# A change to a kernel

A Trainium2 kernel in raw Bass. Each change is traced through the code before it is run; then its result is given, and at the end why.

## The kernel

This version passes the check below.

~~~python
from contextlib import ExitStack
import concourse.bass as bass
import numpy as np
from concourse import mybir
ALU = mybir.AluOpType
ACT = mybir.ActivationFunctionType
F32 = mybir.dt.float32
F32R = mybir.dt.float32r
I32 = mybir.dt.int32
P = 128
FIELDS, DIM = 40, 64
DUOS = FIELDS // 2
BLOCK = 512
SUB = BLOCK // P
CHUNK = 8
HALF = CHUNK // 2
W_SLOTS = 5
W_AHEAD = TAIL = 2
STACK_DUOS = 4
ROW_SLOTS = 10
U_SLOTS = 3
PROD_SLOTS = 8
LOOK = 3
LOOK_FIRST = [1] * 8 + [2] * 12
LOW_LAG = 1
VECTOR_LOWS = 12
EARLY = 3
TILES = [(i, m) for i in range(FIELDS - 2, -1, -1) for m in range(DUOS - 1, (i + 1) // 2 - 1, -1)]
NT = len(TILES)
GROUP = 8
GROUPS = NT // GROUP
PAIRS2 = NT // 2
CHUNKS = NT // CHUNK
K_GROUPS = 64 // GROUP
ZK = -(-NT // 64)
Z_LAST = NT - 64 * (ZK - 1)
DENSE_ROW = 96
FIRST_TILE = {i: min(t for t, (f, _) in enumerate(TILES) if f == i) for i in range(FIELDS - 1)}
LAST_TILE = {i: max(t for t, (f, _) in enumerate(TILES) if f == i) for i in range(FIELDS - 1)}
def pair_index(i, j):
    return i * (2 * FIELDS - i - 1) // 2 + j - i - 1
def z_place(t):
    k, r = divmod(t, 64)
    strips = 4 if k < ZK - 1 else 3
    return k, r % strips, 2 * (r // strips)
def duo_tiles_before(n):
    return n * n
def w1_rows(n_dense):
    rows = np.zeros((P, ZK), np.int32)
    for t, (i, m) in enumerate(TILES):
        k, strip, r = z_place(t)
        for par in range(2):
            j = 2 * m + par
            if j > i:
                rows[32 * strip + r + par, k] = pair_index(i, j)
    n_pairs = FIELDS * (FIELDS - 1) // 2
    rows[DENSE_ROW:DENSE_ROW + n_dense, ZK - 1] = n_pairs + np.arange(n_dense)
    return rows
def chunk_segments(c):
    out, t = [], CHUNK * c
    while t < CHUNK * (c + 1):
        i = TILES[t][0]
        n = min(LAST_TILE[i] + 1, (t // HALF + 1) * HALF) - t
        m_low = TILES[t + n - 1][1]
        out.append((t - CHUNK * c, i, m_low, n))
        t += n
    return out
def weight_place(t):
    c = t // CHUNK
    for pos, i, m_low, n in chunk_segments(c):
        if pos <= t - CHUNK * c < pos + n:
            return c % W_SLOTS, pos + TILES[t][1] - m_low
    raise AssertionError
WEIGHTS_AT = {}
for _c in range(CHUNKS):
    WEIGHTS_AT.setdefault(max(0, _c - W_SLOTS + 1), []).append(_c)
_dmas = [len(chunk_segments(c)) for c in range(CHUNKS)]
for _c in range(CHUNKS):
    for _pos, _i, _m, _n in chunk_segments(_c):
        if _i == 0 and _m == 0:
            _dmas[_c] += 1
RAW_DMAS = [sum(_dmas[c % 2:c + 1:2]) for c in range(CHUNKS)]
def duos_at(first):
    at = {}
    for n in range(EARLY, DUOS):
        look = LOOK if not first else LOOK_FIRST[n]
        g = max(0, duo_tiles_before(n) // GROUP - look)
        if n >= STACK_DUOS:
            g = max(g, (duo_tiles_before(n - STACK_DUOS + 1) - 1) // GROUP + 1)
        assert g <= duo_tiles_before(n) // GROUP
        at.setdefault(g, []).append(n)
    return at
LOW_AT = {}
for _n in range(VECTOR_LOWS, DUOS):
    _k = min(max(_n + 1, 4 + duo_tiles_before(_n) // 12), _n + ROW_SLOTS - 1)
    LOW_AT.setdefault(_k, []).append(_n)
GATHERS_AT = {6: [10], 7: [11], 8: [12], 9: [13], 10: [14], 11: [15], 12: [16, 17], 13: [18, 19],
              14: [0, 1], 15: [2, 3], 16: [4, 5], 17: [6], 18: [7], 19: [8, 9]}
def order_of_period(first=False, last=False):
    mlp_at = {0: ("l1", 0, -1), 2: ("l1", 1, -1), 3: ("l1", 2, -1), 4: ("l1", 3, -1),
              5: ("l2", 0, -1), 6: ("l2", 1, -1), 8: ("l3", 0, -1)}
    g1, g2 = GROUPS - 2, GROUPS - 1
    if first:
        out = [("duo", 0, 0), ("duo", 1, 0), ("duo", 2, 0)]
    else:
        out = [("duo", 0, 0), ("main", g1, -1), ("duo", 1, 0), ("sum", g1 - 1, -1), ("duo", 2, 0),
               ("main", g2, -1), ("sum", g1, -1), ("sum", g2, -1)]
    if last:
        return [ev for ev in out if ev[0] != "duo"] + [mlp_at[k] for k in sorted(mlp_at)]
    for g in range(GROUPS - TAIL):
        duos = [("duo", n, 0) for n in duos_at(first).get(g, [])]
        out += duos[:1] + [("main", g, 0)] + duos[1:]
        if not first and g in mlp_at:
            out.append(mlp_at[g])
        if g:
            out.append(("sum", g - 1, 0))
        if g == GROUPS - 10:
            out.append(("dense", 0, 0))
    return out
def is_first(b):
    return isinstance(b, int) and b == 0
def fields_of(n):
    m = DUOS - 1 - n
    return [f for f in (2 * m + 1, 2 * m) if f < FIELDS - 1]
def lows_at(order):
    at = {}
    for k, (what, n, _) in enumerate(order):
        if what == "duo":
            _, g, before = next(ev for ev in order[k:] if ev[0] == "main")
            pair = LOW_LAG
            if not before:
                pair = max(0, min(pair, (duo_tiles_before(n) - GROUP * g) // 2 - 1))
            at.setdefault((g, before, pair), []).append(n)
    return at
def turn_uses(order):
    events = [ev for ev in order if ev[0] in ("duo", "l1", "l2", "l3", "dense")]
    return {ev: u for u, ev in enumerate(events)}
def dlrm_tower(nc, dense_ctx, ids, tables, W_top1, b_top1, W_top2, b_top2, W_top3, W_pair,
               w1_row_ids, out):
    BATCH, N_DENSE = dense_ctx.shape
    H1, H2 = W_top2.shape
    M1, M2 = H1 // P, H2 // P
    NB = BATCH // BLOCK
    NS = BATCH // P
    assert M1 == 4 and M2 == 2 and GROUPS * GROUP == NT and CHUNKS * CHUNK == NT
    order_first, order_later, order_last = (order_of_period(first=True), order_of_period(),
                                            order_of_period(last=True))
    uses_first, uses_later, uses_last = map(turn_uses, (order_first, order_later, order_last))
    n_first, n_later = len(uses_first), len(uses_later)
    def moves(b, n):
        of_slot = [len(fields_of(k)) for k in range(n % STACK_DUOS, DUOS, STACK_DUOS)]
        return 2 * 16 * (sum(of_slot) * b + sum(of_slot[:n // STACK_DUOS + 1]))
    def mlp_bank(use):
        return u_ps[:, use, :] if use < 2 * U_SLOTS else turn_ps
    def turns_before(b):
        return 0 if is_first(b) else b * n_later + (n_first - n_later)
    with ExitStack() as ctx:
        def sb(name, shape, dt=F32):
            return ctx.enter_context(nc.sbuf_tensor(name, shape, dt))
        def psum(name, shape):
            return ctx.enter_context(nc.psum_tensor(name, shape, F32))
        def sem(name):
            return ctx.enter_context(nc.semaphore(name))
        u_ps = psum("u_ps", [P, 2 * U_SLOTS, BLOCK])
        z_ps = psum("z_ps", [P, BLOCK])
        turn_ps = psum("turn_ps", [P, BLOCK])
        rows = sb("rows", [P, ROW_SLOTS, SUB, P])
        x_exact = sb("x_exact", [P, DUOS, BLOCK])
        x_stack = sb("x_stack", [P, 2 * STACK_DUOS, 2, BLOCK], F32R)
        w_ring = sb("w_ring", [P, W_SLOTS, CHUNK * P], F32R)
        raw_or_h1 = sb("raw_or_h1", [P, 4, BLOCK])
        prod = sb("prod", [P, PROD_SLOTS, 2, BLOCK])
        z_sb = sb("z_sb", [P, ZK, BLOCK])
        h2_sb = sb("h2_sb", [P, M2, BLOCK])
        y_row = sb("y_row", [P, BLOCK])
        w1_sb = sb("w1_sb", [P, ZK, H1])
        w2_sb = sb("w2_sb", [P, M1, H2])
        w3_sb = sb("w3_sb", [P, M2])
        b1_sb = sb("b1_sb", [P, M1])
        b2_sb = sb("b2_sb", [P, M2])
        ident = sb("ident", [P, P])
        ones_both = sb("ones_both", [P, 62])
        ones_odd = sb("ones_odd", [P, 62])
        dense_all = sb("dense_all", [P, NS, N_DENSE])
        dense_blk = sb("dense_blk", [P, SUB, N_DENSE])
        ids_all = sb("ids_all", [P, NS, FIELDS], I32)
        ids_blk = [sb(f"ids_blk{h}", [P, SUB, FIELDS // 2], I32) for h in range(2)]
        w1_ids = sb("w1_ids", [P, ZK], I32)
        raw, split_hi, split_lo = raw_or_h1[:, 0:2], raw_or_h1[:, 2].bitcast(F32R), raw_or_h1[:, 3].bitcast(F32R)
        h1_sb = raw_or_h1
        w_split = nc.dram_tensor("w_split", (CHUNKS, P, CHUNK * P), F32, kind="Internal").ap()
        ids_in = sem("ids_in")
        w1_ids_in = sem("w1_ids_in")
        dense_in = sem("dense_in")
        mlp_in = sem("mlp_in")
        w1_in = sem("w1_in")
        rows_in = [sem(f"rows_in{s}") for s in range(ROW_SLOTS)]
        raw_in = [sem(f"raw_in{s}") for s in range(2)]
        w_in = [sem(f"w_in{s}") for s in range(W_SLOTS)]
        w_stored = sem("w_stored")
        ids_copied = sem("ids_copied")
        rows_free = sem("rows_free")
        ident_zero = sem("ident_zero")
        ident_done = sem("ident_done")
        ones_zero = sem("ones_zero")
        ones_done = sem("ones_done")
        whi_done = sem("whi_done")
        wlo_done = sem("wlo_done")
        hi_done = sem("hi_done")
        lo_done = sem("lo_done")
        lo_odd_done = sem("lo_odd_done")
        dense_copied = sem("dense_copied")
        stacked = [sem(f"stacked{s}") for s in range(STACK_DUOS)]
        turned = sem("turned")
        turn_read = sem("turn_read")
        mains_done = sem("mains_done")
        prods_done = sem("prods_done")
        sums_done = sem("sums_done")
        z_read = sem("z_read")
        y_done = sem("y_done")
        y_out = sem("y_out")
        block = ctx.enter_context(nc.Block())
        @block.sync
        def _(sp):
            sp.dma_start(ids_all[:], ids.rearrange("(s p) f -> p s f", p=P)).then_inc(ids_in, 16)
            def load_raw(c):
                for pos, i, m_low, n in chunk_segments(c):
                    half, at = divmod(pos, HALF)
                    dst = raw[half * DIM:(half + 1) * DIM, c % 2, at * P:(at + n) * P].rearrange(
                        "d (q e) -> d q e", e=DIM)
                    first, skip = 2 * m_low, 0
                    if first == i == 0:
                        sp.dma_start(dst[:, 0], W_pair[0]).then_inc(raw_in[c % 2], 16)
                        first, skip = 1, 1
                    lo = pair_index(i, first)
                    sp.dma_start(dst[:, skip:], W_pair[lo:lo + 2 * n - skip].rearrange(
                        "q d e -> d q e")).then_inc(raw_in[c % 2], 16)
            def load_small():
                sp.dma_start(w2_sb[:], W_top2.rearrange("(k p) n -> p k n", p=P)).then_inc(mlp_in, 16)
                sp.dma_start(w3_sb[:], W_top3.rearrange("(k p) o -> p (k o)", p=P),
                             allow_slow_non_contiguous=True).then_inc(mlp_in, 16)
                sp.dma_start(b1_sb[:], b_top1.rearrange("(m p) -> p m", p=P),
                             allow_slow_non_contiguous=True).then_inc(mlp_in, 16)
                sp.dma_start(b2_sb[:], b_top2.rearrange("(m p) -> p m", p=P),
                             allow_slow_non_contiguous=True).then_inc(mlp_in, 16)
                sp.dma_start(w1_ids[:], w1_row_ids).then_inc(w1_ids_in, 16)
                sp.dma_start(dense_all[:], dense_ctx.rearrange("(s p) f -> p s f", p=P)).then_inc(dense_in, 16)
            def store_chunk(c):
                sp.wait_ge(wlo_done, c + 1)
                for half in range(2):
                    own, cols = slice(half * DIM, (half + 1) * DIM), slice(half * HALF * P, (half + 1) * HALF * P)
                    sp.dma_start(w_split[c, 0:DIM, cols], split_hi[own].bitcast(F32)).then_inc(w_stored, 16)
                    sp.dma_start(w_split[c, DIM:P, cols], split_lo[own].bitcast(F32)).then_inc(w_stored, 16)
                if c + 2 < CHUNKS:
                    load_raw(c + 2)
            def load_first(c):
                sp.wait_ge(w_stored, 64 * (c + 1))
                if c >= W_SLOTS:
                    sp.wait_ge(mains_done, CHUNK * (c + 1 - W_SLOTS))
                sp.dma_start(w_ring[:, c % W_SLOTS, :].bitcast(F32), w_split[c]).then_inc(w_in[c % W_SLOTS], 16)
            def load_chunk(b, c):
                sp.wait_ge(mains_done, NT * b + CHUNK * (c + 1 - W_SLOTS))
                sp.dma_start(w_ring[:, c % W_SLOTS, :].bitcast(F32), w_split[c]).then_inc(w_in[c % W_SLOTS], 16)
            def move_across(b, n):
                def move(f, to_stack, from_stack):
                    own, other = (slice(0, DIM), slice(DIM, P)) if f % 2 == 0 else (slice(DIM, P), slice(0, DIM))
                    x = x_stack[:, 2 * (n % STACK_DUOS) + f % 2]
                    sp.dma_start(x[other, to_stack, :].bitcast(F32), x[own, from_stack, :].bitcast(F32)).then_inc(
                        stacked[n % STACK_DUOS], 16)
                sp.wait_ge(hi_done, DUOS * b + n + 1)
                for f in fields_of(n):
                    move(f, 1 - f % 2, f % 2)
                sp.wait_ge(lo_done, DUOS * b + n + 1)
                move(fields_of(n)[-1], 0, 1)
                if n >= 1:
                    sp.wait_ge(lo_odd_done, (DUOS - 1) * b + n)
                    move(fields_of(n)[0], 1, 0)
            def run_period(b, order):
                for what, n, before in order:
                    c = n + W_AHEAD
                    if what == "duo":
                        move_across(b, n)
                    elif what == "main" and is_first(b):
                        for split in WEIGHTS_AT.get(n + 1, []):
                            store_chunk(split)
                        if n + W_SLOTS - 1 < CHUNKS:
                            load_first(n + W_SLOTS - 1)
                    elif what == "main" and c < CHUNKS:
                        load_chunk(b + before, c)
                    elif what == "main" and order is not order_last:
                        load_chunk(b, c - CHUNKS)
            load_raw(0)
            load_raw(1)
            load_small()
            for c in WEIGHTS_AT[0]:
                store_chunk(c)
                if c >= 1:
                    load_first(c - 1)
            run_period(0, order_first)
            sp.wait_ge(w_stored, 64 * CHUNKS)
            with sp.Fori(1, NB) as b:
                run_period(b, order_later)
        @block.gpsimd
        def _(pool):
            nc.gpsimd.memset(ident[:], 0.0).then_inc(ident_zero, 1)
            pool.wait_ge(ident_zero, 1)
            nc.gpsimd.affine_select(out=ident[:], in_=ident[:], compare_op=ALU.not_equal, fill=1.0,
                                    base=0, pattern=[[-1, P]], channel_multiplier=1).then_inc(ident_done, 1)
            def copy_ids(b, half):
                nc.gpsimd.tensor_copy(
                    ids_blk[half][:],
                    ids_all[:, bass.ds(b * SUB, SUB), (1 - half) * FIELDS // 2:(2 - half) * FIELDS // 2],
                ).then_inc(ids_copied, 1)
                pool.wait_ge(ids_copied, 2 * b + half + 1)
            def gather(n, par):
                half = n // ROW_SLOTS
                f = 2 * (DUOS - 1 - n) + par
                at = f - (1 - half) * FIELDS // 2
                for s in range(SUB):
                    nc.gpsimd.indirect_dma_start(
                        rows[:, n % ROW_SLOTS, s, par * DIM:(par + 1) * DIM], None, tables[f],
                        bass.IndirectOffsetOnAxis(ap=ids_blk[half][:, s, at:at + 1], axis=0),
                    ).then_inc(rows_in[n % ROW_SLOTS], 16)
            def low_half(b, n):
                pool.wait_ge(hi_done, DUOS * b + n + 1)
                x = x_stack[0:DIM, 2 * (n % STACK_DUOS)]
                nc.gpsimd.tensor_tensor(x[:, 1, :], x_exact[0:DIM, n, :], x[:, 0, :].bitcast(F32),
                                        ALU.subtract).then_inc(lo_done, 1)
            def gather_duo(b, n, uses_before, uses, between=()):
                half = n // ROW_SLOTS
                if n % ROW_SLOTS == 0:
                    if not is_first(b):
                        for s in range(ROW_SLOTS):
                            pool.wait_ge(rows_in[s], 2 * SUB * 16 * (2 * b + half - 1))
                    copy_ids(b, half)
                if half == 1:
                    pool.wait_ge(turned, turns_before(b) + uses["duo", n - ROW_SLOTS, 0] + 1)
                elif not is_first(b):
                    pool.wait_ge(turned, turns_before(b - 1) + uses_before["duo", n + ROW_SLOTS, 0] + 1)
                pool.sem_inc(rows_free, 1)
                gather(n, 1)
                for low in between:
                    if low == VECTOR_LOWS:
                        pool.wait_ge(lo_done, VECTOR_LOWS)
                    low_half(0, low)
                gather(n, 0)
            pool.wait_ge(ids_in, 16)
            for k in range(DUOS + ROW_SLOTS):
                if k < DUOS:
                    gather_duo(0, k, None, uses_first, LOW_AT.get(k, []))
                else:
                    gather_duo(1, k - DUOS, uses_first, None, LOW_AT.get(k, []))
                if k == DUOS + 1:
                    pool.wait_ge(w1_ids_in, 16)
                    for t in range(ZK):
                        nc.gpsimd.indirect_dma_start(
                            w1_sb[:, t, :], None, W_top1,
                            bass.IndirectOffsetOnAxis(ap=w1_ids[:, t:t + 1], axis=0)).then_inc(w1_in, 16)
            with pool.Fori(1, NB - 1) as b:
                for n in range(DUOS):
                    low_half(b, n)
                    for k in GATHERS_AT.get(n, []):
                        if k >= ROW_SLOTS:
                            gather_duo(b, k, uses_later, uses_later)
                        else:
                            gather_duo(b + 1, k, uses_later, uses_later)
            for n in range(DUOS):
                low_half(NB - 1, n)
                for k in GATHERS_AT.get(n, []):
                    if k >= ROW_SLOTS:
                        gather_duo(NB - 1, k, uses_later, uses_later)
        @block.tensor
        def _(pe):
            def turn_bank(b, use):
                if not (is_first(b) and use == 0):
                    pe.wait_ge(turn_read, turns_before(b) + use)
                return turn_ps
            def duo(b, n, use):
                bank = turn_bank(b, use)
                pe.wait_ge(rows_in[n % ROW_SLOTS], 2 * SUB * 16 * (2 * b + n // ROW_SLOTS + 1))
                for s in range(SUB):
                    op = pe.transpose(bank[:, s * P:(s + 1) * P], rows[:, n % ROW_SLOTS, s, :], ident[:])
                op.then_inc(turned, 1)
            def main(b, g):
                for t in range(GROUP * g, GROUP * g + GROUP):
                    i, m = TILES[t]
                    c = t // CHUNK
                    q = t // 2
                    if t % CHUNK == 0:
                        pe.wait_ge(w_in[c % W_SLOTS], b * (16 * CHUNKS // W_SLOTS) + 16 * (c // W_SLOTS + 1))
                    n = DUOS - 1 - i // 2
                    if t == duo_tiles_before(n):
                        pe.wait_ge(hi_done, DUOS * b + n + 1)
                        pe.wait_ge(lo_done, DUOS * b + n + 1)
                        if n >= 1:
                            pe.wait_ge(lo_odd_done, (DUOS - 1) * b + n)
                        pe.wait_ge(stacked[n % STACK_DUOS], moves(b, n))
                    if t % 2 == 0 and q >= U_SLOTS:
                        pe.wait_ge(prods_done, PAIRS2 * b + q - U_SLOTS + 1)
                    elif t % 2 == 0 and not is_first(b):
                        held = max(h for h in range(PAIRS2) if h % U_SLOTS == q)
                        pe.wait_ge(prods_done, PAIRS2 * b + held - PAIRS2 + 1)
                    slot, pos = weight_place(t)
                    w = w_ring[:, slot, pos * P:(pos + 1) * P]
                    x = x_stack[:, 2 * (n % STACK_DUOS) + i % 2]
                    u = u_ps[:, 2 * (q % U_SLOTS) + t % 2, :]
                    pe.matmul(u, w, x[:, 0, :], start=True, stop=False)
                    pe.matmul(u, w, x[:, 1, :], start=False, stop=True).then_inc(mains_done, 1)
            def sums(b, g):
                for t in range(GROUP * g, GROUP * g + GROUP):
                    i, m = TILES[t]
                    k, strip, row = z_place(t)
                    if t % 2 == 0:
                        pe.wait_ge(prods_done, PAIRS2 * b + t // 2 + 1)
                    if t == 64 * k and not (is_first(b) and k == 0):
                        pe.wait_ge(z_read, ZK * b + k)
                    ones = ones_odd if i == 2 * m else ones_both
                    strips = 4 if k < ZK - 1 else 3
                    r = t - 64 * k
                    tiles = 64 if k < ZK - 1 else Z_LAST
                    op = pe.matmul(z_ps[32 * strip:32 * strip + 32, :], ones[:, 30 - row:62 - row],
                                   prod[:, t // 2 % PROD_SLOTS, t % 2, :],
                                   start=(r < strips), stop=(r >= tiles - strips))
                op.then_inc(sums_done, 1)
            def mlp(b, ev, use):
                if b is not NB:
                    bank = turn_bank(b, use)
                else:
                    bank = mlp_bank(use)
                    if ev in (("l2", 0, -1), ("l3", 0, -1)):
                        pe.wait_ge(turn_read, turns_before(b) + use)
                if ev[0] == "l1":
                    if ev[1] == 0:
                        pe.wait_ge(w1_in, 16 * ZK)
                        pe.wait_ge(mlp_in, 64)
                    cols = slice(ev[1] * P, (ev[1] + 1) * P)
                    for k in range(ZK):
                        if ev[1] == 0 and k in (0, ZK - 1):
                            pe.wait_ge(z_read, ZK * (b - 1) + (ZK - 1 if k == 0 else ZK))
                        op = pe.matmul(bank[:], w1_sb[:, k, cols], z_sb[:, k, :], start=(k == 0), stop=(k == ZK - 1))
                elif ev[0] == "l2":
                    cols = slice(ev[1] * P, (ev[1] + 1) * P)
                    for k in range(M1):
                        op = pe.matmul(bank[:], w2_sb[:, k, cols], h1_sb[:, k, :], start=(k == 0), stop=(k == M1 - 1))
                else:
                    for k in range(M2):
                        op = pe.matmul(bank[0:1, :], w3_sb[:, k:k + 1], h2_sb[:, k, :],
                                       start=(k == 0), stop=(k == M2 - 1))
                op.then_inc(turned, 1)
            def dense(b, use):
                bank = turn_bank(b, use)
                pe.wait_ge(dense_copied, b + 1)
                for s in range(SUB):
                    op = pe.transpose(bank[0:N_DENSE, s * P:(s + 1) * P], dense_blk[:, s, :], ident[:])
                op.then_inc(turned, 1)
            def run_period(b, order, uses):
                for ev in order:
                    what, n, before = ev
                    if what == "duo":
                        duo(b, n, uses[ev])
                    elif what == "main":
                        main(b + before, n)
                    elif what == "sum":
                        sums(b + before, n)
                    elif what == "dense":
                        dense(b, uses[ev])
                    elif what in ("l1", "l2", "l3"):
                        mlp(b, ev, uses[ev])
            pe.wait_ge(ident_done, 1)
            pe.wait_ge(ones_done, 1)
            run_period(0, order_first, uses_first)
            with pe.Fori(1, NB) as b:
                run_period(b, order_later, uses_later)
            run_period(NB, order_last, uses_last)
        @block.vector
        def _(dve):
            nc.vector.memset(ones_both[:], 0.0)
            nc.vector.memset(z_sb[DENSE_ROW:P, ZK - 1, :], 0.0).then_inc(ones_zero, 1)
            nc.vector.memset(ones_odd[:], 0.0).then_inc(ones_zero, 1)
            dve.wait_ge(ones_zero, 2)
            nc.vector.memset(ones_both[0:DIM, 30:31], 1.0)
            nc.vector.memset(ones_both[DIM:P, 31:32], 1.0)
            nc.vector.memset(ones_odd[DIM:P, 31:32], 1.0).then_inc(ones_done, 1)
            def weight_low(c):
                dve.wait_ge(whi_done, c + 1)
                nc.vector.tensor_tensor(split_lo, raw[:, c % 2], split_hi.bitcast(F32),
                                        ALU.subtract).then_inc(wlo_done, 1)
            def low_half_even(n):
                dve.wait_ge(hi_done, n + 1)
                x = x_stack[0:DIM, 2 * (n % STACK_DUOS)]
                nc.vector.tensor_tensor(x[:, 1, :], x_exact[0:DIM, n, :], x[:, 0, :].bitcast(F32),
                                        ALU.subtract).then_inc(lo_done, 1)
            def low_half_odd(b, n):
                dve.wait_ge(hi_done, DUOS * b + n + 1)
                x = x_stack[DIM:P, 2 * (n % STACK_DUOS) + 1]
                nc.vector.tensor_tensor(x[:, 0, :], x_exact[DIM:P, n, :], x[:, 1, :].bitcast(F32),
                                        ALU.subtract).then_inc(lo_odd_done, 1)
            def products(b, q, x_ready):
                t = 2 * q
                for tt in (t, t + 1):
                    n = DUOS - 1 - TILES[tt][1]
                    if TILES[tt][0] == 2 * TILES[tt][1]:
                        dve.wait_ge(turn_read, x_ready(n))
                dve.wait_ge(mains_done, NT * b + t + 2)
                if not (is_first(b) and q < PROD_SLOTS):
                    dve.wait_ge(sums_done, GROUPS * b + (t - 2 * PROD_SLOTS) // GROUP + 1)
                n0, n1 = (DUOS - 1 - TILES[tt][1] for tt in (t, t + 1))
                bank = 2 * (q % U_SLOTS)
                if n1 == n0 + 1:
                    op = nc.vector.tensor_tensor(prod[:, q % PROD_SLOTS], u_ps[:, bank:bank + 2, :],
                                                 x_exact[:, n0:n0 + 2, :], ALU.mult)
                else:
                    nc.vector.tensor_tensor(prod[:, q % PROD_SLOTS, 0], u_ps[:, bank, :], x_exact[:, n0, :], ALU.mult)
                    op = nc.vector.tensor_tensor(prod[:, q % PROD_SLOTS, 1], u_ps[:, bank + 1, :],
                                                 x_exact[:, n1, :], ALU.mult)
                op.then_inc(prods_done, 1)
            def run_period(b, order, uses):
                lows = lows_at(order)
                for what, n, before in order:
                    def x_ready(duo):
                        return turns_before(b) + (uses["duo", duo, 0] + 1 if not before else 0)
                    if what == "main":
                        for pair in range(GROUP // 2):
                            for duo in lows.get((n, before, pair), []):
                                if is_first(b) and duo < VECTOR_LOWS:
                                    low_half_even(duo)
                                if duo >= 1:
                                    low_half_odd(b, duo)
                            products(b + before, GROUP // 2 * n + pair, x_ready)
                        if is_first(b):
                            for c in WEIGHTS_AT.get(n + 1, []):
                                weight_low(c)
            for c in WEIGHTS_AT[0]:
                weight_low(c)
            run_period(0, order_first, uses_first)
            with dve.Fori(1, NB) as b:
                run_period(b, order_later, uses_later)
            run_period(NB, order_last, uses_last)
        @block.scalar
        def _(act):
            def weight_high(c):
                act.wait_ge(raw_in[c % 2], 16 * RAW_DMAS[c])
                if c >= 1:
                    act.wait_ge(w_stored, 64 * c)
                nc.scalar.copy(split_hi, raw[:, c % 2]).then_inc(whi_done, 1)
            def turn_bank(b, use):
                act.wait_ge(turned, turns_before(b) + use + 1)
                return turn_ps
            def duo(b, n, use):
                first = is_first(b)
                bank = turn_bank(b, use)
                if not first:
                    t = FIRST_TILE[0] + n
                    act.wait_ge(prods_done, PAIRS2 * (b - 1) + t // 2 + 1)
                nc.scalar.copy(x_exact[:, n, :], bank[:]).then_inc(turn_read, 1)
                if n >= STACK_DUOS:
                    act.wait_ge(mains_done, NT * b + duo_tiles_before(n - STACK_DUOS + 1))
                elif not first:
                    held = max(h for h in range(DUOS) if h % STACK_DUOS == n)
                    act.wait_ge(mains_done, NT * (b - 1) + duo_tiles_before(held + 1))
                act.wait_ge(turn_read, turns_before(b) + use + 1)
                for f in fields_of(n):
                    at, hi = (slice(0, DIM), 0) if f % 2 == 0 else (slice(DIM, P), 1)
                    x = x_stack[:, 2 * (n % STACK_DUOS) + f % 2]
                    op = nc.scalar.copy(x[at, hi, :], x_exact[at, n, :])
                op.then_inc(hi_done, 1)
            def move_z(b, k):
                act.wait_ge(sums_done, GROUPS * b + min(K_GROUPS * (k + 1), GROUPS))
                rows_used = P if k < ZK - 1 else DENSE_ROW
                nc.scalar.copy(z_sb[0:rows_used, k, :], z_ps[0:rows_used, :]).then_inc(z_read, 1)
            def mlp(b, ev, use):
                bank = turn_bank(b, use) if b is not NB else mlp_bank(use)
                if b is NB:
                    act.wait_ge(turned, turns_before(b) + use + 1)
                if ev[0] == "l1":
                    if ev[1] == 0:
                        act.wait_ge(w_stored, 64 * CHUNKS)
                    nc.scalar.activation(h1_sb[:, ev[1], :], bank[:], ACT.Relu,
                                         bias=b1_sb[:, ev[1]:ev[1] + 1]).then_inc(turn_read, 1)
                elif ev[0] == "l2":
                    nc.scalar.activation(h2_sb[:, ev[1], :], bank[:], ACT.Relu,
                                         bias=b2_sb[:, ev[1]:ev[1] + 1]).then_inc(turn_read, 1)
                else:
                    nc.scalar.copy(y_row[0:1, :], bank[0:1, :]).then_inc(turn_read, 1)
                    act.wait_ge(turn_read, turns_before(b) + use + 1)
                    act.dma_start(out.rearrange("n o -> o n")[:, bass.ds((b - 1) * BLOCK, BLOCK)],
                                  y_row[0:1, :]).then_inc(y_out, 16)
            def dense(b, use):
                bank = turn_bank(b, use)
                if not is_first(b):
                    act.wait_ge(y_out, 16 * b)
                nc.scalar.copy(z_sb[DENSE_ROW:DENSE_ROW + N_DENSE, ZK - 1, :], bank[0:N_DENSE]).then_inc(turn_read, 1)
            def copy_dense(b):
                if not is_first(b):
                    act.wait_ge(turned, turns_before(b))
                nc.scalar.copy(dense_blk[:], dense_all[:, bass.ds(b * SUB, SUB), :]).then_inc(dense_copied, 1)
            def run_period(b, order, uses):
                for ev in order:
                    what, n, before = ev
                    if what == "duo":
                        duo(b, n, uses[ev])
                    elif what == "main":
                        if is_first(b):
                            for c in WEIGHTS_AT.get(n + 1, []):
                                weight_high(c)
                        if n == 6:
                            copy_dense(b)
                    elif what == "sum":
                        if n % K_GROUPS == K_GROUPS - 1 or n == GROUPS - 1:
                            move_z(b + before, n // K_GROUPS)
                    elif what == "dense":
                        dense(b, uses[ev])
                    else:
                        mlp(b, ev, uses[ev])
            for c in WEIGHTS_AT[0]:
                weight_high(c)
            act.wait_ge(dense_in, 16)
            act.wait_ge(mlp_in, 64)
            act.wait_ge(ones_zero, 2)
            run_period(0, order_first, uses_first)
            with act.Fori(1, NB) as b:
                run_period(b, order_later, uses_later)
            run_period(NB, order_last, uses_last)
            act.wait_ge(y_out, 16 * NB)
def kernel(**inputs):
    import concourse.bacc as bacc
    from concourse.bass_utils import run_bass_kernel_spmd
    nc = bacc.Bacc("TRN2", target_bir_lowering=False, num_devices=1)
    arrays = {}
    def dram(name, a):
        arrays[name] = np.ascontiguousarray(a)
        return nc.dram_tensor(name, a.shape, mybir.dt.from_np(arrays[name].dtype), kind="ExternalInput").ap()
    args = {k: dram("in_" + k, np.asarray(v)) for k, v in inputs.items()}
    tables = [args[f"tbl_{f}"] for f in range(FIELDS)]
    rows = dram("w1_row_ids", w1_rows(args["dense_ctx"].shape[1]))
    out = nc.dram_tensor("out_y", (args["dense_ctx"].shape[0], 1), F32, kind="ExternalOutput").ap()
    dlrm_tower(nc, args["dense_ctx"], args["ids"], tables, args["W_top1"], args["b_top1"], args["W_top2"],
               args["b_top2"], args["W_top3"], args["L0_rec_W"], rows, out)
    r = run_bass_kernel_spmd(nc, [arrays], core_ids=[0])
    return r.results[0]["out_y"]
~~~

## The check

Each version is built for the chip and then run in the instruction-level simulator with its race detector on. The run must end, and the outputs must be finite and agree with the reference within bounds. A version can fail by a data race, a semaphore race, a deadlock, NaN or inf, wrong values, a read of memory that it has not written, or a refusal by the build. The simulator fills memory that was never written with NaN and refuses most reads of bytes that still belong to an earlier tile.

## Change 1, to the kernel above

~~~diff
--- before.py
+++ after.py
@@ -15,6 +15,8 @@
 CHUNK = 8
 HALF = CHUNK // 2
 W_SLOTS = 5
+RAW_SLOTS = 4
+SPLIT_SLOTS = 2
 W_AHEAD = TAIL = 2
 STACK_DUOS = 4
 ROW_SLOTS = 10
@@ -71,15 +73,14 @@
         if pos <= t - CHUNK * c < pos + n:
             return c % W_SLOTS, pos + TILES[t][1] - m_low
     raise AssertionError
-WEIGHTS_AT = {}
-for _c in range(CHUNKS):
-    WEIGHTS_AT.setdefault(max(0, _c - W_SLOTS + 1), []).append(_c)
+WEIGHTS_AT = {g: [g + W_SLOTS - 1] for g in range(1, CHUNKS - W_SLOTS + 1)}
+FIRST_WEIGHTS = W_SLOTS - 3
 _dmas = [len(chunk_segments(c)) for c in range(CHUNKS)]
 for _c in range(CHUNKS):
     for _pos, _i, _m, _n in chunk_segments(_c):
         if _i == 0 and _m == 0:
             _dmas[_c] += 1
-RAW_DMAS = [sum(_dmas[c % 2:c + 1:2]) for c in range(CHUNKS)]
+RAW_DMAS = [sum(_dmas[c % RAW_SLOTS:c + 1:RAW_SLOTS]) for c in range(CHUNKS)]
 def duos_at(first):
     at = {}
     for n in range(EARLY, DUOS):
@@ -142,6 +143,7 @@
     M1, M2 = H1 // P, H2 // P
     NB = BATCH // BLOCK
     NS = BATCH // P
+    assert CHUNKS % SPLIT_SLOTS == 0
     assert M1 == 4 and M2 == 2 and GROUPS * GROUP == NT and CHUNKS * CHUNK == NT
     order_first, order_later, order_last = (order_of_period(first=True), order_of_period(),
                                             order_of_period(last=True))
@@ -169,6 +171,8 @@
         x_stack = sb("x_stack", [P, 2 * STACK_DUOS, 2, BLOCK], F32R)
         w_ring = sb("w_ring", [P, W_SLOTS, CHUNK * P], F32R)
         raw_or_h1 = sb("raw_or_h1", [P, 4, BLOCK])
+        split_hi = sb("split_hi", [P, SPLIT_SLOTS, BLOCK], F32R)
+        split_lo = sb("split_lo", [P, SPLIT_SLOTS, BLOCK], F32R)
         prod = sb("prod", [P, PROD_SLOTS, 2, BLOCK])
         z_sb = sb("z_sb", [P, ZK, BLOCK])
         h2_sb = sb("h2_sb", [P, M2, BLOCK])
@@ -186,7 +190,7 @@
         ids_all = sb("ids_all", [P, NS, FIELDS], I32)
         ids_blk = [sb(f"ids_blk{h}", [P, SUB, FIELDS // 2], I32) for h in range(2)]
         w1_ids = sb("w1_ids", [P, ZK], I32)
-        raw, split_hi, split_lo = raw_or_h1[:, 0:2], raw_or_h1[:, 2].bitcast(F32R), raw_or_h1[:, 3].bitcast(F32R)
+        raw = raw_or_h1
         h1_sb = raw_or_h1
         w_split = nc.dram_tensor("w_split", (CHUNKS, P, CHUNK * P), F32, kind="Internal").ap()
         ids_in = sem("ids_in")
@@ -195,9 +199,9 @@
         mlp_in = sem("mlp_in")
         w1_in = sem("w1_in")
         rows_in = [sem(f"rows_in{s}") for s in range(ROW_SLOTS)]
-        raw_in = [sem(f"raw_in{s}") for s in range(2)]
+        raw_in = [sem(f"raw_in{s}") for s in range(RAW_SLOTS)]
         w_in = [sem(f"w_in{s}") for s in range(W_SLOTS)]
-        w_stored = sem("w_stored")
+        w_stored = [sem(f"w_stored{s}") for s in range(SPLIT_SLOTS)]
         ids_copied = sem("ids_copied")
         rows_free = sem("rows_free")
         ident_zero = sem("ident_zero")
@@ -226,15 +230,15 @@
             def load_raw(c):
                 for pos, i, m_low, n in chunk_segments(c):
                     half, at = divmod(pos, HALF)
-                    dst = raw[half * DIM:(half + 1) * DIM, c % 2, at * P:(at + n) * P].rearrange(
+                    dst = raw[half * DIM:(half + 1) * DIM, c % RAW_SLOTS, at * P:(at + n) * P].rearrange(
                         "d (q e) -> d q e", e=DIM)
                     first, skip = 2 * m_low, 0
                     if first == i == 0:
-                        sp.dma_start(dst[:, 0], W_pair[0]).then_inc(raw_in[c % 2], 16)
+                        sp.dma_start(dst[:, 0], W_pair[0]).then_inc(raw_in[c % RAW_SLOTS], 16)
                         first, skip = 1, 1
                     lo = pair_index(i, first)
                     sp.dma_start(dst[:, skip:], W_pair[lo:lo + 2 * n - skip].rearrange(
-                        "q d e -> d q e")).then_inc(raw_in[c % 2], 16)
+                        "q d e -> d q e")).then_inc(raw_in[c % RAW_SLOTS], 16)
             def load_small():
                 sp.dma_start(w2_sb[:], W_top2.rearrange("(k p) n -> p k n", p=P)).then_inc(mlp_in, 16)
                 sp.dma_start(w3_sb[:], W_top3.rearrange("(k p) o -> p (k o)", p=P),
@@ -249,12 +253,14 @@
                 sp.wait_ge(wlo_done, c + 1)
                 for half in range(2):
                     own, cols = slice(half * DIM, (half + 1) * DIM), slice(half * HALF * P, (half + 1) * HALF * P)
-                    sp.dma_start(w_split[c, 0:DIM, cols], split_hi[own].bitcast(F32)).then_inc(w_stored, 16)
-                    sp.dma_start(w_split[c, DIM:P, cols], split_lo[own].bitcast(F32)).then_inc(w_stored, 16)
-                if c + 2 < CHUNKS:
-                    load_raw(c + 2)
+                    sp.dma_start(w_split[c, 0:DIM, cols], split_hi[own, c % SPLIT_SLOTS].bitcast(F32)).then_inc(
+                        w_stored[c % SPLIT_SLOTS], 16)
+                    sp.dma_start(w_split[c, DIM:P, cols], split_lo[own, c % SPLIT_SLOTS].bitcast(F32)).then_inc(
+                        w_stored[c % SPLIT_SLOTS], 16)
+                if c + RAW_SLOTS < CHUNKS:
+                    load_raw(c + RAW_SLOTS)
             def load_first(c):
-                sp.wait_ge(w_stored, 64 * (c + 1))
+                sp.wait_ge(w_stored[c % SPLIT_SLOTS], 64 * (c // SPLIT_SLOTS + 1))
                 if c >= W_SLOTS:
                     sp.wait_ge(mains_done, CHUNK * (c + 1 - W_SLOTS))
                 sp.dma_start(w_ring[:, c % W_SLOTS, :].bitcast(F32), w_split[c]).then_inc(w_in[c % W_SLOTS], 16)
@@ -280,6 +286,9 @@
                     c = n + W_AHEAD
                     if what == "duo":
                         move_across(b, n)
+                        if is_first(b) and n < EARLY:
+                            store_chunk(FIRST_WEIGHTS + n)
+                            load_first(FIRST_WEIGHTS + n - 1)
                     elif what == "main" and is_first(b):
                         for split in WEIGHTS_AT.get(n + 1, []):
                             store_chunk(split)
@@ -289,15 +298,16 @@
                         load_chunk(b + before, c)
                     elif what == "main" and order is not order_last:
                         load_chunk(b, c - CHUNKS)
-            load_raw(0)
-            load_raw(1)
+            for c in range(RAW_SLOTS):
+                load_raw(c)
             load_small()
-            for c in WEIGHTS_AT[0]:
+            for c in range(FIRST_WEIGHTS):
                 store_chunk(c)
                 if c >= 1:
                     load_first(c - 1)
             run_period(0, order_first)
-            sp.wait_ge(w_stored, 64 * CHUNKS)
+            for s in range(SPLIT_SLOTS):
+                sp.wait_ge(w_stored[s], 64 * (CHUNKS // SPLIT_SLOTS))
             with sp.Fori(1, NB) as b:
                 run_period(b, order_later)
         @block.gpsimd
@@ -483,7 +493,8 @@
             nc.vector.memset(ones_odd[DIM:P, 31:32], 1.0).then_inc(ones_done, 1)
             def weight_low(c):
                 dve.wait_ge(whi_done, c + 1)
-                nc.vector.tensor_tensor(split_lo, raw[:, c % 2], split_hi.bitcast(F32),
+                slot = c % SPLIT_SLOTS
+                nc.vector.tensor_tensor(split_lo[:, slot], raw[:, c % RAW_SLOTS], split_hi[:, slot].bitcast(F32),
                                         ALU.subtract).then_inc(wlo_done, 1)
             def low_half_even(n):
                 dve.wait_ge(hi_done, n + 1)
@@ -519,7 +530,9 @@
                 for what, n, before in order:
                     def x_ready(duo):
                         return turns_before(b) + (uses["duo", duo, 0] + 1 if not before else 0)
-                    if what == "main":
+                    if what == "duo" and is_first(b) and n < EARLY:
+                        weight_low(FIRST_WEIGHTS + n)
+                    elif what == "main":
                         for pair in range(GROUP // 2):
                             for duo in lows.get((n, before, pair), []):
                                 if is_first(b) and duo < VECTOR_LOWS:
@@ -530,7 +543,7 @@
                         if is_first(b):
                             for c in WEIGHTS_AT.get(n + 1, []):
                                 weight_low(c)
-            for c in WEIGHTS_AT[0]:
+            for c in range(FIRST_WEIGHTS):
                 weight_low(c)
             run_period(0, order_first, uses_first)
             with dve.Fori(1, NB) as b:
@@ -539,10 +552,10 @@
         @block.scalar
         def _(act):
             def weight_high(c):
-                act.wait_ge(raw_in[c % 2], 16 * RAW_DMAS[c])
-                if c >= 1:
-                    act.wait_ge(w_stored, 64 * c)
-                nc.scalar.copy(split_hi, raw[:, c % 2]).then_inc(whi_done, 1)
+                act.wait_ge(raw_in[c % RAW_SLOTS], 16 * RAW_DMAS[c])
+                if c >= SPLIT_SLOTS:
+                    act.wait_ge(w_stored[c % SPLIT_SLOTS], 64 * (c // SPLIT_SLOTS))
+                nc.scalar.copy(split_hi[:, c % SPLIT_SLOTS], raw[:, c % RAW_SLOTS]).then_inc(whi_done, 1)
             def turn_bank(b, use):
                 act.wait_ge(turned, turns_before(b) + use + 1)
                 return turn_ps
@@ -574,7 +587,7 @@
                     act.wait_ge(turned, turns_before(b) + use + 1)
                 if ev[0] == "l1":
                     if ev[1] == 0:
-                        act.wait_ge(w_stored, 64 * CHUNKS)
+                        act.wait_ge(wlo_done, CHUNKS)
                     nc.scalar.activation(h1_sb[:, ev[1], :], bank[:], ACT.Relu,
                                          bias=b1_sb[:, ev[1]:ev[1] + 1]).then_inc(turn_read, 1)
                 elif ev[0] == "l2":
@@ -599,6 +612,8 @@
                     what, n, before = ev
                     if what == "duo":
                         duo(b, n, uses[ev])
+                        if is_first(b) and n < EARLY:
+                            weight_high(FIRST_WEIGHTS + n)
                     elif what == "main":
                         if is_first(b):
                             for c in WEIGHTS_AT.get(n + 1, []):
@@ -612,7 +627,7 @@
                         dense(b, uses[ev])
                     else:
                         mlp(b, ev, uses[ev])
-            for c in WEIGHTS_AT[0]:
+            for c in range(FIRST_WEIGHTS):
                 weight_high(c)
             act.wait_ge(dense_in, 16)
             act.wait_ge(mlp_in, 64)
~~~

### Trace

1. Hunks, in order.
 - Constants: `RAW_SLOTS = 4`, `SPLIT_SLOTS = 2`. `WEIGHTS_AT` now covers g = 1..45, `FIRST_WEIGHTS = 2`, and `RAW_DMAS` sums with stride 4. An assert on `CHUNKS % SPLIT_SLOTS` is added.
 - Buffers: new `split_hi`, `split_lo` of [P, 2, 512] F32R; `raw` is now all four slots of `raw_or_h1`.
 - Semaphores: `raw_in` becomes 4, `w_stored` becomes 2.
 - SP: `load_raw` slot c % 4; `store_chunk` per split slot, prefetching c + 4; `load_first` waits per parity. `store_chunk` and `load_first` are added after `move_across` for first-period duos 0..2. Prologue and closing waits change.
 - DVE: `weight_low` slots; `weight_low(FIRST_WEIGHTS + n)` at duo events 0..2; prologue shortened.
 - ACT: `weight_high` slots and waits; the l1 guard becomes `wlo_done`; `weight_high(FIRST_WEIGHTS + n)` after duos 0..2; prologue shortened.

2. Counts. Field i has 20 - (i+1)//2 tiles. The total is 2·(1+…+19) + 20 = 400, so CHUNKS = GROUPS = 50 and 50 % 2 = 0. Chunks 0,1 come in the prologue, 2,3,4 at duos 0,1,2, and 5..49 at mains 0..44 through `WEIGHTS_AT.get(n + 1)`. The first period has mains 0..47, so every chunk is split once, in the same order on SP, DVE and ACT.

3. Ring loads. The prologue issues `load_first(0)`; duos 0,1,2 issue 1,2,3; main n issues n + 4, from 4 at main 0 to 49 at main 45. Each follows its own store in SP order: main 0 needs chunk 4, stored at duo 2. None is missing.

4. Raw slots. `load_raw(c + 4)` overwrites slot c % 4 after `sp.wait_ge(wlo_done, c + 1)`. `weight_low(c)` itself waited for `whi_done`, so both readers of the slot are finished. `RAW_DMAS[5]` sums chunks 1 and 5, which matches `raw_in[1]`. The second load is issued only after the first load's full count was consumed, so increments do not mix.

5. Split slots. Could `weight_high(c)` overwrite a slot still being stored? It waits for `w_stored[c % 2]` at 64·(c//2). For c = 2 that is 64 (store 0), for c = 4 it is 128 (stores 0 and 2), for c = 49 it is 1536 (24 odd stores). `weight_low(c)` inherits this through `whi_done`. One store at a time is in flight per semaphore, so the per-slot count is unambiguous, which is what the Trainium skill's DMA page asks of a shared DMA semaphore.

6. h1 over raw. h1 now overlays only `raw`, and stores read the separate split buffers. `wlo_done >= 50` means every high and low read is over, and each raw DMA was waited for. The overwrite is ordered.

7. Space. In bytes per partition: rows 20480, x_exact 40960, x_stack 32768, w_ring 20480, raw 8192, splits 8192, prod 32768, z_sb 14336, h2 4096, y_row 2048, w1 14336, w2 4096. Together 202752. Small tiles (w3, biases, ident, ones, ids_blk, w1_ids) add 1708, giving 204460. `dense_all`, `ids_all` and `dense_blk` depend on BATCH and N_DENSE, which are not printed. The Trainium skill's SBUF page gives about 208 KiB usable, leaving about 8,400 for them. The total cannot be formed, so a refusal is possible but not shown.

8. Now the new waits placed inside the first period. `order_first` starts duo 0, duo 1, duo 2. `duos_at(first)` puts duo 3 at g = max(0, 9//8 - 1) = 0, so duo 3 and then main 0 follow.
 - SP at duo 0: `move_across(0, 0)`, then `store_chunk(2)`, `load_first(1)`.
 - ACT: duo(0), `weight_high(2)`, duo(1), `weight_high(3)`, duo(2), `weight_high(4)`.
 - DVE: `weight_low(2)`, `weight_low(3)`, `weight_low(4)`, then main 0.

9. First trips. `weight_high(2)` needs `raw_in[2]`, loaded at the start, and `w_stored[0] >= 64`, given by store 0 in SP's prologue. It passes, and `weight_low(2)` follows, giving `wlo_done` 3. `weight_high(3)` needs `w_stored[1] >= 64` (store 1) and also passes, giving `wlo_done` 4. `weight_high(4)` has its raw data, because `store_chunk(0)` issued `load_raw(4)`. It then needs `w_stored[0] >= 128`, which requires the four DMAs of `store_chunk(2)`.

10. Can SP reach `store_chunk(2)`? `move_across(0, 0)` comes first, and it contains `sp.wait_ge(lo_done, DUOS * b + n + 1)`, that is `lo_done >= 1`. Who raises `lo_done` for duo 0? On the Pool engine, first-period low halves come from `LOW_AT`, built from `range(VECTOR_LOWS, DUOS)`, so duos 12..19 only, and `pool.wait_ge(lo_done, VECTOR_LOWS)` holds even duo 12 back. Duos 0..11 come from DVE's `low_half_even`.

11. Where does DVE issue `low_half_even(0)`? `lows_at` maps duo 0 to the next main: g = 0, before = 0, pair = max(0, min(1, 0//2 - 1)) = 0. It is therefore issued inside the main 0 branch. The new branch `if what == "duo" and is_first(b) and n < EARLY` puts `weight_low(4)` ahead of it, and that one waits `dve.wait_ge(whi_done, 5)`.

12. The cycle:
 - DVE: `weight_low(4)` waits `whi_done >= 5`; `low_half_even(0)` is behind it.
 - ACT: `weight_high(4)` waits `w_stored[0] >= 128`.
 - SP: `move_across(0, 0)` waits `lo_done >= 1`; `store_chunk(2)` is behind it.
 - `lo_done` comes only from DVE's `low_half_even(0)`.
 Could another DMA raise `w_stored[0]`? Only stores of even chunks do, all issued by SP, and only store 0 (64) precedes this point. Nothing opens the cycle. The old order issued all five splits in the prologues, before SP met any `lo_done` wait.

13. Weighing. The cycle depends on program order and fixed counts alone, so it holds on every schedule and is met before any main matmul. Slot reuse, h1 overlay and counts are ordered. The only competitor is a space refusal for a large unprinted BATCH. The forecast is a deadlock in the first period, with SP, ACT and DVE waiting on each other.

Verdict before the run: it deadlocks (chance of passing: 3 in 100).

### Result

The version deadlocked.

~~~text
DeadlockException: Deadlock detected!
simulate(): machine quiescent with 13 timeline(s) still parked — deadlock:
  Core 0: PL waits for PE, PE waits for PL.
  The program has branches, so an instruction said to be still to come may never run.
  Core 0: PL is stuck at I-1507 (EventSemaphore, just before kernel.py:330): turned (Sem142) is 4 and must be >= 5. PE I-3053 (Matmult, kernel.py:392) would add 1, but comes 25 instructions after I-3022, where PE is stuck; 51 more instructions would add to it.
  Core 0: PE is stuck at I-3022 (EventSemaphore, just before kernel.py:417): lo_done (Sem135) is 0 and must be >= 1. PL I-1574 (TensorTensor, kernel.py:337) would add 1, but comes 44 instructions after I-1507, wher
~~~

## Trying a fix

Step 12 found this cycle. The printed `lo_done` at 0 of 1 on PE is its missing increment; PL's `turned` at 4 of 5 is downstream. The message is cut before SP, ACT and DVE. `store_chunk(2)` must precede `move_across(0, 0)` on SP.

~~~diff
--- before.py
+++ after.py
@@ -286,8 +286,8 @@
                     c = n + W_AHEAD
                     if what == "duo":
-                        move_across(b, n)
                         if is_first(b) and n < EARLY:
                             store_chunk(FIRST_WEIGHTS + n)
                             load_first(FIRST_WEIGHTS + n - 1)
+                        move_across(b, n)
                     elif what == "main" and is_first(b):
                         for split in WEIGHTS_AT.get(n + 1, []):
~~~

`store_chunk(2)` needs only `wlo_done` 3, which duo 0 on ACT and `weight_low(2)` supply. It then raises `w_stored[0]` to 128, so `weight_high(4)`, `weight_low(4)` and `low_half_even(0)` follow. Chunks 3 and 4 need no later event either, and main 0 finds its moves and weights. Counts and space stay unchanged. The remaining risk is a race or a later wait that the deadlock hid; the traced slot and semaphore orders make that unlikely. Chance of passing: 90 in 100.

The patched version passed the check.

The run confirms that the ring is open and that no later fault that the check sees was hidden behind it; the patched version was not run on a chip. The patch cures the fault. Each of the first three moves now stands behind its chunk's `wlo_done`. "Must precede" was too strict: it is enough here that `store_chunk(2)` comes before the `lo_done` wait inside `move_across(0, 0)`. "Chunks 3 and 4 need no later event either" is false: their stores stand behind moves fed by DVE's `main` 0 branch, harmlessly.

## Why change 1 failed

The rule comes from the code: queues run in order and wait for fixed counts, so work queued ahead of a producer must not depend, directly or through other queues, on that producer's output. On DVE, `weight_low(4)` stood ahead of `low_half_even(0)` before the change too. What closed the ring is that `store_chunk(2)`, on which `weight_low(4)` depends through ACT, moved from SP's prologue to behind SP's first `lo_done` wait. A chip would hang too (not run); the Trainium skill's page on debugging hangs names unsatisfiable semaphore waits as a cause.

The trace in hindsight. Steps 8 to 12 decided it, and they hold: the order of the opening duos, `lo_done` for duo 0 supplied only by DVE's `low_half_even(0)`, and the closed ring of SP, ACT and DVE. The recount agrees: 400 tiles and 50 chunks, 64 against 128 on `w_stored[0]`, 5 on `whi_done`, 204460 bytes.

The open doubt was step 7, a refusal for space, which rested on the unprinted BATCH and N_DENSE. The simulator ran, so the build accepted the size, and the patched version keeps the same buffers. The trace did not predict that PE and Pool would be the engines printed; it did place the stop before any main matmul, and PE is indeed parked there. The Pool subtraction that the message offers is duo 12's low half, which itself waits for `lo_done` 12 (step 10), so it is not the missing increment.

To carry over. When prologue work is moved in among steady-state events on several in-order engines, list for each engine the waits now standing ahead of the moved call, and check that the producer of each awaited count is not queued behind a call that itself waits, through any chain of engines, for the moved call.
